# A change to a kernel

A Trainium2 kernel in Tile for eight cores. Each change is traced through the code before it is run; then its result is given, and at the end why.

## The inputs

From the reference program:

~~~python
kernel_name = 'mk_decoder_postln_d1_seqx_r8_867dbf'
~~~

The reference program's inputs, by name, type and shape, before any split over the cores:

~~~text
x: bfloat16 [64, 64, 128]
ctx_1024: bfloat16 [64, 64, 128]
L0_attn_W_in: bfloat16 [512, 128]
L0_attn_conv_w: bfloat16 [256, 1, 3]
L0_attn_conv_b: bfloat16 [256]
L0_attn_W_dt: bfloat16 [256, 256]
L0_attn_A_proj: bfloat16 [256, 256]
L0_attn_B_proj: bfloat16 [256, 256]
L0_attn_C_proj: bfloat16 [256, 256]
L0_attn_W_out: bfloat16 [128, 256]
L0_xattn_ln_m_g: bfloat16 [128]
L0_xattn_ln_m_b: bfloat16 [128]
L0_xattn_ln_l_g: bfloat16 [128]
L0_xattn_ln_l_b: bfloat16 [128]
L0_xattn_Wq: bfloat16 [128, 1024]
L0_xattn_Wkv: bfloat16 [128, 2048]
L0_xattn_Wout: bfloat16 [1024, 128]
L0_ffn_router_w: bfloat16 [32, 128]
L0_ffn_router_bias: bfloat16 [32]
L0_ffn_gate_w: bfloat16 [32, 128, 128]
L0_ffn_up_w: bfloat16 [32, 128, 128]
L0_ffn_down_w: bfloat16 [32, 128, 128]
L0_ffn_sgate_w: bfloat16 [512, 128]
L0_ffn_sup_w: bfloat16 [512, 128]
L0_ffn_sdown_w: bfloat16 [128, 512]
~~~

## The kernel

This version passes the check below. Lines that stand in the diff are not repeated here, as marked.

~~~python
from contextlib import ExitStack
import concourse.bass as bass
from concourse import mybir
from concourse.masks import make_identity
BF = mybir.dt.bfloat16
F32 = mybir.dt.float32
# ... lines 7 to 12 stand in the diff
E = 32
EPS = 1e-5
def input_shard_spec():
    return {
        "x": (ALL, None, None),
        "ctx_1024": (ALL, None, None),
        "L0_xattn_Wq": (None, ALL),
        "L0_xattn_Wout": (ALL, None),
        "L0_ffn_gate_w": (ALL, None, None),
        "L0_ffn_up_w": (ALL, None, None),
        "L0_ffn_down_w": (ALL, None, None),
    }
def kernel(tc, ins, outs):
# ... lines 26 to 32 stand in the diff
    pid = SY.partition_id()
    con = st.enter_context(tc.tile_pool(name="con", bufs=1))
    wk = st.enter_context(tc.tile_pool(name="wk", bufs=2))
    psp = st.enter_context(tc.tile_pool(name="psp", bufs=6, space=bass.MemoryType.PSUM))
    psacc = st.enter_context(tc.tile_pool(name="psacc", bufs=2, space=bass.MemoryType.PSUM))
    cnt = [0]
    def C(shape, dt=BF):
        cnt[0] += 1
        return con.tile(shape, dt, name=f"c{cnt[0]}", tag=f"c{cnt[0]}")
    def W(shape, tag, dt=BF, bufs=None):
        cnt[0] += 1
        kw = {} if bufs is None else {"bufs": bufs}
        return wk.tile(shape, dt, name=f"{tag}{cnt[0]}", tag=tag, **kw)
    def PS(shape, dt=F32):
        cnt[0] += 1
        return psp.tile(list(shape), dt, name=f"ps{cnt[0]}", tag="ps")
    x_sb = C([P, 4, P])
    SY.dma_start(out=x_sb[:], in_=ins["x"].rearrange("(t b) s d -> (b s) t d", b=2))
    win_sb = C([P, 4, P])
# ... lines 52 to 150 stand in the diff
    def m_soft(h):
        ps = PS((P, 2, 256))
        for rc in range(2):
            for dc in range(2):
                T.matmul(ps[:, rc, :], lhsT=wdtT[:, 2 * dc + rc, :], rhs=u[h][:, dc, :], start=(dc == 0), stop=(dc == 1))
        dl[h] = C([P, 2, 256])
        S.activation(dl[h][:], ps[:], ACT.Softplus)
# ... lines 158 to 236 stand in the diff
        ps = PS((P, 2, P))
        T.matmul(ps[:, 0, :], lhsT=qkvT[hs, 0, :], rhs=qkvT[hs, 1, :], start=True, stop=True)
        T.matmul(ps[:, 1, :], lhsT=qkvT[hs, 2, :], rhs=wout_sb[hs, :], start=True, stop=True)
        V.tensor_copy(mine[:, h:4:2, :], ps[:])
# ... lines 241 to 329 stand in the diff
        lg = W([P, 2, E], "lg", F32)
        V.tensor_tensor(lg[:], psr[:], rb_sb[:].unsqueeze(1).to_broadcast([P, 2, E]), ALU.add)
        top = W([P, 2, 8], "top", F32)
        for t in range(2):
# ... lines 334 to 342 stand in the diff
        V.tensor_tensor(em[:], ex[:], msk[:], ALU.mult)
        ss = W([P, 2], "ss", F32)
        V.tensor_reduce(ss[:], em[:], AX.X, ALU.add)
        V.scalar_tensor_tensor(ss[:], zs[:], 1e-12, ss[:], ALU.mult, ALU.max)
        V.reciprocal(ss[:], ss[:])
        wgt = W([P, 2, E], "wgt")
        V.tensor_tensor(wgt[:], em[:], ss[:].unsqueeze(2).to_broadcast([P, 2, E]), ALU.mult)
        psw = PS((E, 2, P), BF)
        for t in range(2):
            T.transpose(psw[:, t, :], wgt[:, t, :], idb[:])
        wT = W([E, 256], "wT")
        V.tensor_copy(wT[:], psw[:].rearrange("p t k -> p (t k)"))
        SY.dma_start(out=wd[h][:, :], in_=wT[:])
        for q in range(4):
            SY.dma_start(out=wbc[h][:, 8 * q:8 * q + 8, :], in_=wd[h][8 * q:8 * q + 8, :].unsqueeze(0).to_broadcast([P, 8, 256]))
# ... lines 358 to 373 stand in the diff
            T.matmul(pg[:, j, :], lhsT=ws[j][0], rhs=x2T[h][:], start=True, stop=True)
        for j in range(2):
            T.matmul(pu[:, j, :], lhsT=ws[j][1], rhs=x2T[h][:], start=True, stop=True)
        sg = W([P, 2, 256], "sg", bufs=4)
# ... lines 378 to 429 stand in the diff
~~~

## The check

Each version is built for the chip and then run in the instruction-level simulator with its race detector on. The run must end, and the outputs must be finite and agree with the reference within bounds. A version can fail by a data race, a semaphore race, a deadlock, NaN or inf, wrong values, a read of memory that it has not written, or a refusal by the build. The simulator fills memory that was never written with NaN and refuses most reads of bytes that still belong to an earlier tile. Tile gives a tile its slot at its first write; tiles of one tag take their slots in the order in which the code first writes them, while other ready work may be reordered; a deadlock over slots is found when the kernel is built.

## Change 1, to the kernel above

~~~diff
--- before.py
+++ after.py
@@ -7,6 +7,7 @@
 ACT = mybir.ActivationFunctionType
 ALU = mybir.AluOpType
 AX = mybir.AxisListType
+ET = mybir.EngineType
 ALL = ("core_a", "core_b", "hbm")
 GROUPS = [list(range(8))]
 P = 128
@@ -26,7 +27,7 @@
     nc = tc.nc
     with ExitStack() as st:
         st.enter_context(nc.allow_low_precision("bf16 pipeline"))
-        st.enter_context(tc.manual_schedule(engines={mybir.EngineType.Activation}))
+        st.enter_context(tc.manual_schedule(engines={ET.Activation, ET.DVE, ET.PE, ET.Pool}))
         _body(tc, nc, ins, outs, st)
 def _body(tc, nc, ins, outs, st):
     V, S, G, T, SY = nc.vector, nc.scalar, nc.gpsimd, nc.tensor, nc.sync
@@ -52,99 +53,104 @@
     S.dma_start(out=win_sb[:], in_=ins["L0_attn_W_in"].rearrange("(c p) i -> p c i", p=P))
     cw_sb = C([P, 2, 3])
     SY.dma_start(out=cw_sb[:], in_=ins["L0_attn_conv_w"].rearrange("(c p) o k -> p c (o k)", p=P))
-    cbr = C([1, 2, P])
-    G.dma_start(out=cbr[:], in_=ins["L0_attn_conv_b"].rearrange("(o c p) -> o c p", o=1, p=P))
     wdt_sb = C([P, 2, 256])
     S.dma_start(out=wdt_sb[:], in_=ins["L0_attn_W_dt"].rearrange("(c p) i -> p c i", p=P))
     a_sb = C([P, 2, 256])
     SY.dma_start(out=a_sb[:], in_=ins["L0_attn_A_proj"].rearrange("(c p) i -> p c i", p=P))
     b_sb = C([P, 2, 256])
     S.dma_start(out=b_sb[:], in_=ins["L0_attn_B_proj"].rearrange("(c p) i -> p c i", p=P))
+    S.preload_act_table_set("natural_log_exp_and_others")
+    idb = C([P, P])
+    make_identity(nc, idb[:])
+    cbr = C([1, 2, P])
+    G.dma_start(out=cbr[:], in_=ins["L0_attn_conv_b"].rearrange("(o c p) -> o c p", o=1, p=P))
     wqkv_sb = C([P, 3, P])
     SY.dma_start(out=wqkv_sb[:, 0, :], in_=ins["L0_xattn_Wq"][:, :])
     SY.dma_start(out=wqkv_sb[:, 1, :], in_=ins["L0_xattn_Wkv"][:, bass.ds(pid * P, P)])
     SY.dma_start(out=wqkv_sb[:, 2, :], in_=ins["L0_xattn_Wkv"][:, bass.ds(pid * P + 1024, P)])
     wout_sb = C([P, P])
     SY.dma_start(out=wout_sb[:], in_=ins["L0_xattn_Wout"][:, :])
+    ctx_sb = C([P, 4, P])
+    cx = ins["ctx_1024"].rearrange("(t b) s d -> s t b d", b=2)
+    SY.dma_start(out=ctx_sb[0:64, :, :], in_=cx[:, :, 1, :])
+    SY.dma_start(out=ctx_sb[64:128, :, :], in_=cx[:, :, 0, :])
+    moe_sb = C([P, 12, P])
+    for i, n in enumerate(["gate_w", "up_w", "down_w"]):
+        SY.dma_start(out=moe_sb[:, 4 * i:4 * i + 4, :], in_=ins["L0_ffn_" + n].rearrange("e h d -> h e d"))
     c_sb = C([P, 2, 256])
     SY.dma_start(out=c_sb[:], in_=ins["L0_attn_C_proj"].rearrange("(c p) i -> p c i", p=P))
     wo_sb = C([P, 256])
     SY.dma_start(out=wo_sb[:], in_=ins["L0_attn_W_out"][:, :])
-    ctx_sb = C([P, 4, P])
-    cx = ins["ctx_1024"].rearrange("(t b) s d -> s t b d", b=2)
-    SY.dma_start(out=ctx_sb[0:64, :, :], in_=cx[:, :, 1, :])
-    SY.dma_start(out=ctx_sb[64:128, :, :], in_=cx[:, :, 0, :])
     gb_sb = C([P, 4, P])
     for i, n in enumerate(["ln_m_g", "ln_m_b", "ln_l_g", "ln_l_b"]):
         G.dma_start(out=gb_sb[:, i, :], in_=ins["L0_xattn_" + n][:].unsqueeze(0).to_broadcast([P, P]))
-    moe_sb = C([P, 12, P])
-    for i, n in enumerate(["gate_w", "up_w", "down_w"]):
-        SY.dma_start(out=moe_sb[:, 4 * i:4 * i + 4, :], in_=ins["L0_ffn_" + n].rearrange("e h d -> h e d"))
-    rw_sb = C([E, P])
-    SY.dma_start(out=rw_sb[:], in_=ins["L0_ffn_router_w"][:, :])
-    rb_sb = C([P, E])
-    G.dma_start(out=rb_sb[:], in_=ins["L0_ffn_router_bias"][:].unsqueeze(0).to_broadcast([P, E]))
     sg_sb = C([P, 4, P])
     SY.dma_start(out=sg_sb[:], in_=ins["L0_ffn_sgate_w"].rearrange("(c p) d -> p c d", p=P))
     su_sb = C([P, 4, P])
     SY.dma_start(out=su_sb[:], in_=ins["L0_ffn_sup_w"].rearrange("(c p) d -> p c d", p=P))
     sd_sb = C([P, 512])
     SY.dma_start(out=sd_sb[:], in_=ins["L0_ffn_sdown_w"][:, :])
-    idb = C([P, P])
-    make_identity(nc, idb[:])
+    rw_sb = C([E, P])
+    SY.dma_start(out=rw_sb[:], in_=ins["L0_ffn_router_w"][:, :])
+    rb_sb = C([P, E])
+    G.dma_start(out=rb_sb[:], in_=ins["L0_ffn_router_bias"][:].unsqueeze(0).to_broadcast([P, E]))
     onesb = C([P, 256])
     V.memset(onesb[:], 1.0)
     xTp = C([P, 8, 66])
     V.memset(xTp[:], 0.0)
-    idf = C([P, P], F32)
-    V.tensor_copy(idf[:], idb[:])
+    dA = [C([P, 8, 64], F32) for _ in range(2)]
+    ux = [C([P, 8, 65]) for _ in range(2)]
     smask = C([P, 8, 65])
+    for h in range(2):
+        G.memset(dA[h][:, :, 0:1], 0.0)
+        G.memset(ux[h][:, :, 0:1], 1.0)
     G.memset(smask[:], 1.0)
     G.memset(smask[:, :, 0:1], 0.0)
-    dA = [C([P, 8, 64], F32) for _ in range(2)]
-    ux = [C([P, 8, 65]) for _ in range(2)]
-    for h in range(2):
-        G.memset(dA[h][:], 0.0)
-        G.memset(ux[h][:], 1.0)
-    pbl = C([P, 2])
-    G.partition_broadcast(pbl[:], onesb[0:1, 0:2], channels=P)
-    cwf = C([P, 2, 3], F32)
-    V.tensor_copy(cwf[:], cw_sb[:])
-    def transp(out_sb, srcs, eng, np_in=P):
-        n = len(srcs)
-        ps = PS((P, n, np_in), BF)
+    etile = C([P, 1], F32)
+    G.memset(etile[:], 2.718281828459045)
+    nhalf = C([P, 1], F32)
+    G.memset(nhalf[:], -0.5)
+    psw = PS((P, 256))
+    for i in range(14):
+        T.matmul(psw[:], lhsT=onesb[:, 0:P], rhs=onesb[:], start=True, stop=True)
+    def tr_mm(srcs, np_in=P):
+        ps = PS((P, len(srcs), np_in), BF)
         for i, s in enumerate(srcs):
             T.transpose(ps[:, i, :], s, idb[:np_in, :np_in])
-        (V.tensor_copy if eng == "v" else S.copy)(out_sb, ps[:])
-    S.preload_act_table_set("natural_log_exp_and_others")
+        return ps
+    def ev(eng, out, in_):
+        (V.tensor_copy if eng == "v" else S.copy)(out, in_)
+    cwf = C([P, 2, 3], F32)
+    for h in range(2):
+        psx = tr_mm([x_sb[:, 2 * h + t, :] for t in range(2)])
+        V.tensor_copy(xTp[:, 4 * h:4 * h + 4, 1:65], psx[:].rearrange("p t (b s) -> p (t b) s", b=2))
+    V.tensor_copy(cwf[:], cw_sb[:])
+    wc = C([P, 2, 3, P])
+    wc2 = C([P, 3, P])
+    for k in range(3):
+        V.tensor_scalar(wc[:, 0, k, :], win_sb[:, 0, :], cwf[:, 0, k:k + 1], None, ALU.mult)
+    for k in range(3):
+        S.activation(wc2[:, k, :], win_sb[:, 1, :], ACT.Copy, scale=cwf[:, 1, k:k + 1])
+    winT = [C([P, 3, P]), C([P, 3, P]), C([P, 2, P])]
+    p0 = tr_mm([win_sb[:, 2, :], win_sb[:, 3, :]])
+    p1 = tr_mm([wc[:, 0, k, :] for k in range(3)])
+    p2 = tr_mm([wc2[:, k, :] for k in range(3)])
+    ev("v", winT[2][:], p0[:])
+    ev("v", winT[0][:], p1[:])
+    ev("s", winT[1][:], p2[:])
     ea_sb = C([P, 2, 256])
-    for h in range(2):
-        psx = PS((P, 2, P), BF)
-        for t in range(2):
-            T.transpose(psx[:, t, :], x_sb[:, 2 * h + t, :], idb[:])
-        V.tensor_copy(xTp[:, 4 * h:4 * h + 4, 1:65], psx[:].rearrange("p t (b s) -> p (t b) s", b=2))
-    wc = C([P, 2, 3, P])
-    for c in range(2):
-        for k in range(3):
-            V.tensor_scalar(wc[:, c, k, :], win_sb[:, c, :], cwf[:, c, k:k + 1], None, ALU.mult)
-    winT = C([P, 8, P])
-    transp(winT[:, 0:3, :], [wc[:, 0, k, :] for k in range(3)], "v")
-    transp(winT[:, 3:6, :], [wc[:, 1, k, :] for k in range(3)], "v")
     S.activation(ea_sb[:], a_sb[:], ACT.Exp)
-    transp(winT[:, 6:8, :], [win_sb[:, 2, :], win_sb[:, 3, :]], "s")
-    def sq(out_sb, w, eng):
-        transp(out_sb, [w[:, dc, rc * P:(rc + 1) * P] for rc in range(2) for dc in range(2)], eng)
+    S.preload_act_table_set("silu_and_others")
+    def sq(w):
+        return [w[:, dc, rc * P:(rc + 1) * P] for rc in range(2) for dc in range(2)]
     wdtT, aT, bT, woT = C([P, 4, P]), C([P, 4, P]), C([P, 4, P]), C([P, 2, P])
-    sq(wdtT[:], wdt_sb, "v")
-    sq(aT[:], ea_sb, "s")
-    sq(bT[:], b_sb, "s")
     u, z, dl, dBu, xs, ds, zd, y = ([None, None] for _ in range(8))
+    psu = [None, None]
     def m_silu(h):
         ps = PS((P, 2, 256))
-        xx = xTp[:, 4 * h:4 * h + 4, :]
         for c in range(2):
             for k in range(3):
-                T.matmul(ps[:, c, :], lhsT=winT[:, 3 * c + k, :], rhs=xx[:, :, k:k + 64], start=(k == 0), stop=False)
+                T.matmul(ps[:, c, :], lhsT=winT[c][:, k, :], rhs=xTp[:, 4 * h:4 * h + 4, k:k + 64], start=(k == 0), stop=False)
             T.matmul(ps[:, c, :], lhsT=cbr[0:1, c, :], rhs=onesb[0:1, :], start=False, stop=True)
         u[h] = C([P, 2, 256])
         S.activation(u[h][:], ps[:], ACT.Silu)
@@ -158,79 +164,109 @@
     def m_z(h):
         ps = PS((P, 2, 256))
         for c in range(2):
-            T.matmul(ps[:, c, :], lhsT=winT[:, 6 + c, :], rhs=xTp[:, 4 * h:4 * h + 4, 1:65], start=True, stop=True)
+            T.matmul(ps[:, c, :], lhsT=winT[2][:, c, :], rhs=xTp[:, 4 * h:4 * h + 4, 1:65], start=True, stop=True)
         z[h] = C([P, 2, 256])
-        S.copy(z[h][:], ps[:])
+        ev("v", z[h][:], ps[:])
+    pab = [None, None]
     def m_ab(h):
         pa, pb = PS((P, 2, 256)), PS((P, 2, 256))
-        for w, ps in ((aT, pa), (bT, pb)):
+        for w, ps in ((bT, pb), (aT, pa)):
             for dc in range(2):
                 for rc in range(2):
                     T.matmul(ps[:, dc, :], lhsT=w[:, 2 * rc + dc, :], rhs=dl[h][:, rc, :], start=(rc == 0), stop=(rc == 1))
         S.activation(dA[h][:, :, 1:64], pa[:].rearrange("p c (b s) -> p (c b) s", s=64)[:, :, 1:64], ACT.Exp, scale=-1.0)
-        dBu[h] = W([P, 2, 256], "pr", F32, bufs=4)
-        V.tensor_tensor(dBu[h][:], pb[:], u[h][:], ALU.mult)
+        pab[h] = pb
+    def m_dbu(h):
+        dBu[h] = W([P, 2, 256], "pr", F32, bufs=6)
+        V.tensor_tensor(dBu[h][:], pab[h][:], u[h][:], ALU.mult)
+    def m_scan(h):
         xs[h] = C([P, 2, 256])
         V.tensor_tensor_scan(xs[h][:].rearrange("p c f -> p (c f)"), dA[h][:].rearrange("p r s -> p (r s)"),
                              dBu[h][:].rearrange("p c f -> p (c f)"), 0.0, ALU.mult, ALU.add)
+    def m_ux(h):
         V.tensor_tensor(ux[h][:, :, 1:65], u[h][:].rearrange("p c (b s) -> p (c b) s", s=64),
                         xs[h][:].rearrange("p c (b s) -> p (c b) s", s=64), ALU.mult)
+    def m_dscan(h):
         ds[h] = C([P, 8, 65])
         V.tensor_tensor_scan(ds[h][:].rearrange("p r s -> p (r s)"), smask[:].rearrange("p r s -> p (r s)"),
                              ux[h][:].rearrange("p r s -> p (r s)"), 0.0, ALU.mult, ALU.add)
         zd[h] = C([P, 2, 256])
         V.tensor_tensor(zd[h][:].rearrange("p c (b s) -> p (c b) s", s=64), ds[h][:, :, 1:65],
                         z[h][:].rearrange("p c (b s) -> p (c b) s", s=64), ALU.mult)
-    def ln_stats(src, name, extra=False):
-        st6 = W([P, 2, 6], "st6", F32)
-        mv = W([P, 2, 2], "mv", F32)
-        for t in range(2):
+    pc = [None, None]
+    def m_c(h):
+        pc[h] = PS((P, 2, 256))
+        for rc in range(2):
+            for dc in range(2):
+                T.matmul(pc[h][:, rc, :], lhsT=c_sb[:, dc, rc * P:(rc + 1) * P], rhs=xs[h][:, dc, :], start=(dc == 0), stop=(dc == 1))
+    po = [None, None]
+    def m_y(h):
+        y[h] = C([P, 2, 256])
+        V.tensor_tensor(y[h][:], pc[h][:], zd[h][:], ALU.mult)
+    def m_out(h):
+        po[h] = PS((P, 2, P))
+        for t in range(2):
+            T.matmul(po[h][:, t, :], lhsT=xc[h][:, t, :], rhs=idb[:], start=True, stop=False)
+            for rc in range(2):
+                T.matmul(po[h][:, t, :], lhsT=y[h][:, rc, t * P:(t + 1) * P], rhs=woT[:, rc, :], start=False, stop=(rc == 1))
+    def bn(src, n, name):
+        st6 = W([P, n, 6], f"st6{n}", F32)
+        mv = W([P, n, 2], f"mv{n}", F32)
+        for t in range(n):
             V.bn_stats(st6[:, t, :], src[:, t, :])
-        for t in range(2):
+        for t in range(n):
             V.bn_aggr(mv[:, t, :], st6[:, t, :])
-        n = 2 if extra else 1
-        ve = W([P, n, 2], "ve", F32)
-        rs = W([P, n, 2], "rs", F32)
-        V.tensor_scalar(ve[:, 0, :], mv[:, :, 1], EPS, None, ALU.add)
-        if extra:
-            V.tensor_scalar(ve[:, 1, :], mv[:, :, 1], 1.0 + EPS, EPS * EPS, ALU.mult, ALU.add)
+        return mv
+    def rs_act(mv):
+        ve = W([P, 2], "ve", F32)
+        rs = W([P, 2], "rs", F32)
+        V.tensor_scalar(ve[:], mv[:, :, 1], EPS, None, ALU.add)
         S.activation(ve[:], ve[:], ACT.Ln)
         S.activation(rs[:], ve[:], ACT.Exp, scale=-0.5)
-        return mv, rs
+        return rs
+    def rs_pool(mv):
+        ve = W([P, 2], "ve", F32)
+        rs = W([P, 2], "rs", F32)
+        V.tensor_scalar(ve[:], mv[:, :, 1], EPS, None, ALU.add)
+        G.tensor_tensor(rs[:], ve[:], nhalf[:].to_broadcast([P, 2]), ALU.pow)
+        return rs
     KV = [C([P, 2, 2, P]) for _ in range(2)]
     kvT = [C([P, 4, P]) for _ in range(2)]
     x1 = [C([P, 2, P], F32) for _ in range(2)]
-    def m_out(h):
-        ps = PS((P, 2, 256))
-        y[h] = C([P, 2, 256])
-        for rc in range(2):
-            for dc in range(2):
-                T.matmul(ps[:, rc, :], lhsT=c_sb[:, dc, rc * P:(rc + 1) * P], rhs=xs[h][:, dc, :], start=(dc == 0), stop=(dc == 1))
-        V.tensor_tensor(y[h][:], ps[:], zd[h][:], ALU.mult)
-        po = PS((P, 2, P))
-        xx = xTp[:, 4 * h:4 * h + 4, 1:65]
-        for t in range(2):
-            T.matmul(po[:, t, :], lhsT=xc[h][:, t, :], rhs=idb[:], start=True, stop=False)
-            for rc in range(2):
-                T.matmul(po[:, t, :], lhsT=y[h][:, rc, t * P:(t + 1) * P], rhs=woT[:, rc, :], start=False, stop=(rc == 1))
-        mv, rs = ln_stats(po, f"a{h}", True)
-        t1 = W([P, 2, P], "t1", F32)
-        for t in range(2):
-            V.scalar_tensor_tensor(t1[:, t, :], po[:, t, :], mv[:, t, 0:1], gb_sb[:, 2, :], ALU.subtract, ALU.mult)
-        for t in range(2):
-            V.scalar_tensor_tensor(KV[h][0:64, t, 0, :], t1[0:64, t, :], rs[0:64, 1, t:t + 1], gb_sb[0:64, 3, :], ALU.mult, ALU.add)
-            V.scalar_tensor_tensor(KV[h][64:128, t, 1, :], t1[64:128, t, :], rs[64:128, 1, t:t + 1], gb_sb[64:128, 3, :], ALU.mult, ALU.add)
-        for t in range(2):
-            V.tensor_scalar(x1[h][:, t, :], po[:, t, :], mv[:, t, 0:1], rs[:, 0, t:t + 1], ALU.subtract, ALU.mult)
+    def m_ln(h):
+        mv = bn(po[h], 2, "a")
+        ve = W([P, 2, 2], "ve2", F32)
+        rs = W([P, 2, 2], "rs2", F32)
+        nb = W([P, 2, 2], "nb2", F32)
+        V.tensor_scalar(ve[:, 1, :], mv[:, :, 1], 1.0 + EPS, EPS * EPS, ALU.mult, ALU.add)
+        V.tensor_scalar(ve[:, 0, :], mv[:, :, 1], EPS, None, ALU.add)
+        S.activation(ve[:], ve[:], ACT.Ln)
+        S.activation(rs[:], ve[:], ACT.Exp, scale=-0.5)
+        for k in range(2):
+            V.scalar_tensor_tensor(nb[:, k, :], mv[:, :, 0], -1.0, rs[:, k, :], ALU.mult, ALU.mult)
+        n = W([P, 2, P], "nrm")
+        for t in range(2):
+            S.activation(n[:, t, :], po[h][:, t, :], ACT.Identity, scale=rs[:, 1, t:t + 1], bias=nb[:, 1, t:t + 1])
+        ng = W([P, 2, P], "nrmg")
+        V.tensor_tensor(ng[:], n[:], gb_sb[:, 2:3, :].to_broadcast([P, 2, P]), ALU.mult)
+        V.tensor_tensor(KV[h][0:64, :, 0, :], ng[0:64], gb_sb[0:64, 3:4, :].to_broadcast([64, 2, P]), ALU.add)
+        V.tensor_tensor(KV[h][64:128, :, 1, :], ng[64:128], gb_sb[64:128, 3:4, :].to_broadcast([64, 2, P]), ALU.add)
+        for t in range(2):
+            S.activation(x1[h][:, t, :], po[h][:, t, :], ACT.Identity, scale=rs[:, 0, t:t + 1], bias=nb[:, 0, t:t + 1])
         KVb = KV[h][:].rearrange("p t k d -> p (t k) d")
-        transp(kvT[h][:], [KVb[:, b, :] for b in range(4)], "v")
-    xc = [C([P, 2, P]) for _ in range(2)]
-    for h in range(2):
-        G.tensor_copy(xc[h][:].rearrange("p t (b s) -> p (t b) s", b=2), xTp[:, 4 * h:4 * h + 4, 1:65])
-    for h in range(2):
-        m_silu(h)
+        ps = tr_mm([KVb[:, b, :] for b in range(4)])
+        ev("v", kvT[h][:], ps[:])
+    p0 = tr_mm(sq(wdt_sb))
+    ev("v", wdtT[:], p0[:])
+    m_silu(0)
+    m_silu(1)
     qkvT = C([P, 3, P])
-    transp(qkvT[:], [wqkv_sb[:, i, :] for i in range(3)], "v")
+    p0 = tr_mm([wqkv_sb[:, i, :] for i in range(3)])
+    ev("v", qkvT[:], p0[:])
+    p0 = tr_mm(sq(b_sb))
+    ev("v", bT[:], p0[:])
+    p0 = tr_mm(sq(ea_sb))
+    ev("v", aT[:], p0[:])
     mine = C([P, 4, P])
     for h in range(2):
         hs = slice(64 * h, 64 * h + 64)
@@ -241,89 +277,124 @@
     mn = C([P, 8, 4, P])
     emine = C([P, 12, P])
     eall = C([P, 8, 12, P])
-    for h in range(2):
-        m_soft(h)
-    for h in range(2):
-        m_z(h)
+    m_soft(0)
+    m_soft(1)
     S.preload_act_table_set("natural_log_exp_and_others")
-    transp(woT[:], [wo_sb[:, 0:P], wo_sb[:, P:2 * P]], "v")
-    for h in range(2):
-        m_ab(h)
-    for i in range(3):
-        transp(emine[:, 4 * i:4 * i + 4, :], [moe_sb[:, j, :] for j in range(4 * i, 4 * i + 4)], "s")
+    m_z(0)
+    m_ab(0)
+    m_z(1)
+    cmv = bn(ctx_sb, 4, "c")
+    xc = [C([P, 2, P]) for _ in range(2)]
     with tc.collective(replica_groups=GROUPS, shared_outs=[mn[:], eall[:]], sems=2) as cc:
         i0 = cc.remote_dma_broadcast_einops(mn[:], mine[:], remote_sem=cc.sems[0], repeat="R p k f -> S p R k f")
+        for h in range(2):
+            G.tensor_copy(xc[h][:].rearrange("p t (b s) -> p (t b) s", b=2), xTp[:, 4 * h:4 * h + 4, 1:65])
+        m_dbu(0)
+        m_scan(0)
+        m_ab(1)
+        m_ux(0)
+        m_c(0)
+        m_dscan(0)
+        crs = C([P, 4], F32)
+        cve = C([P, 4], F32)
+        G.tensor_scalar(cve[:], cmv[:, :, 1], EPS, None, ALU.add)
+        G.tensor_tensor(crs[:], cve[:], nhalf[:].to_broadcast([P, 4]), ALU.pow)
+        cn = C([P, 4, P])
+        for t in range(4):
+            G.tensor_scalar(cn[:, t, :], ctx_sb[:, t, :], cmv[:, t, 0:1], crs[:, t:t + 1], ALU.subtract, ALU.mult)
+        cg = C([P, 4, P])
+        for h in range(2):
+            G.tensor_tensor(cg[:, 2 * h:2 * h + 2, :], cn[:, 2 * h:2 * h + 2, :], gb_sb[:, 0:1, :].to_broadcast([P, 2, P]), ALU.mult)
+            G.tensor_tensor(KV[h][0:64, :, 1, :], cg[0:64, 2 * h:2 * h + 2, :], gb_sb[0:64, 1:2, :].to_broadcast([64, 2, P]), ALU.add)
+            G.tensor_tensor(KV[h][64:128, :, 0, :], cg[64:128, 2 * h:2 * h + 2, :], gb_sb[64:128, 1:2, :].to_broadcast([64, 2, P]), ALU.add)
+        for i in range(3):
+            p0 = tr_mm([moe_sb[:, j, :] for j in range(4 * i, 4 * i + 4)])
+            ev("s", emine[:, 4 * i:4 * i + 4, :], p0[:])
         i1 = cc.remote_dma_broadcast_einops(eall[:], emine[:], remote_sem=cc.sems[1], repeat="R p k f -> S p R k f")
         cc.wait_inc(cc.sems[0], i0, acquire=[mn[:]])
         cc.wait_inc(cc.sems[1], i1, acquire=[eall[:]])
-    for h in range(2):
-        mv, rs = ln_stats(ctx_sb[:, 2 * h:2 * h + 2, :], f"c{h}")
-        cn = W([P, 2, P], "cn", F32)
-        for t in range(2):
-            V.scalar_tensor_tensor(cn[:, t, :], ctx_sb[:, 2 * h + t, :], mv[:, t, 0:1], gb_sb[:, 0, :], ALU.subtract, ALU.mult)
-            V.scalar_tensor_tensor(KV[h][0:64, t, 1, :], cn[0:64, t, :], rs[0:64, 0, t:t + 1], gb_sb[0:64, 1, :], ALU.mult, ALU.add)
-            V.scalar_tensor_tensor(KV[h][64:128, t, 0, :], cn[64:128, t, :], rs[64:128, 0, t:t + 1], gb_sb[64:128, 1, :], ALU.mult, ALU.add)
+    pbl = C([P, 2])
+    G.partition_broadcast(pbl[:], onesb[0:1, 0:2], channels=P)
+    p0 = tr_mm([wo_sb[:, 0:P], wo_sb[:, P:2 * P]])
+    ev("s", woT[:], p0[:])
+    m_y(0)
+    m_dbu(1)
     m_out(0)
+    m_ln(0)
     qM = [C([P, 16, 256]) for _ in range(2)]
     x2 = [C([P, 2, P], F32) for _ in range(2)]
     pat = [None, None]
-    def a_q(h):
+    at = {}
+    def a_q(h, rng):
         latT = kvT[h][:].rearrange("p (t b) (c j) -> p t (b c) j", b=2, c=2)[:, :, 0:4:3, :]
-        for i in range(8):
+        for i in rng:
             ps = PS((P, 2, 256))
             for j in range(2):
                 T.matmul(ps[:, j, :], lhsT=mn[:, i, j, :], rhs=latT, start=True, stop=True)
-            (V.tensor_copy if i % 2 else S.copy)(qM[h][:, 2 * i:2 * i + 2, :], ps[:])
-    def a_core(h, t):
-        KVb = KV[h][:].rearrange("p t k d -> p (t k) d")
-        pk = W([P, 16, 2, 64], "pk")
+            ev("v" if i % 2 else "s", qM[h][:, 2 * i:2 * i + 2, :], ps[:])
+    def a_s(h, t):
         psl = PS((P, 512))
-        prs = []
-        for bb in range(2):
-            b = 2 * t + bb
-            pr = W([P, 2, 512], "pr", bufs=4)
-            for j in range(2):
+        pr = [W([P, 2, 512], "pr", bufs=6) for _ in range(2)]
+        for j in range(2):
+            for bb in range(2):
+                b = 2 * t + bb
                 ps = PS((P, 512))
                 T.matmul(ps[:], lhsT=kvT[h][:, b, :], rhs=qM[h][:, 8 * j:8 * j + 8, 64 * b:64 * b + 64], start=True, stop=True)
-                S.activation(pr[:, j, :], ps[:], ACT.Exp, scale=0.125)
+                S.activation(pr[bb][:, j, :], ps[:], ACT.Exp, scale=0.125)
+        for j in range(2):
+            for bb in range(2):
                 g = 2 * bb + j
-                T.matmul(psl[32 * g:32 * g + 32, :], lhsT=onesb[:, 0:32], rhs=pr[:, j, :], start=True, stop=True, tile_position=(0, 32 * g))
-            prs.append(pr)
+                T.matmul(psl[32 * g:32 * g + 32, :], lhsT=onesb[:, 0:32], rhs=pr[bb][:, j, :], start=True, stop=True, tile_position=(0, 32 * g))
+        at[h, t] = [psl, pr, None]
+    def a_n(h, t):
+        psl, pr, _ = at[h, t]
         Ls = W([P, 512], "Ls", F32)
         Rb = W([P, 512], "Rb")
         S.activation(Ls[:], psl[:], ACT.Ln)
         S.activation(Rb[:], Ls[:], ACT.Exp, scale=-1.0)
+        rbc = []
+        for g in range(4):
+            r = W([P, 512], "rbc", bufs=8)
+            G.partition_broadcast(r[:], Rb[32 * g:32 * g + 1, :], channels=P)
+            rbc.append(r)
+        at[h, t][2] = rbc
+    def a_p(h, t):
+        _, pr, rbc = at[h, t]
+        KVb = KV[h][:].rearrange("p t k d -> p (t k) d")
+        pk = W([P, 16, 2, 64], "pk")
         for bb in range(2):
-            b = 2 * t + bb
             for j in range(2):
-                g = 2 * bb + j
-                rbc = W([P, 512], "rbc", bufs=4)
-                G.partition_broadcast(rbc[:], Rb[32 * g:32 * g + 1, :], channels=P)
                 ps = PS((P, 512))
-                T.matmul(ps[:], lhsT=KVb[:, b, :], rhs=prs[bb][:, j, :], start=True, stop=True)
+                T.matmul(ps[:], lhsT=KVb[:, 2 * t + bb, :], rhs=pr[bb][:, j, :], start=True, stop=True)
                 V.tensor_tensor(pk[:, 8 * j:8 * j + 8, bb, :], ps[:].rearrange("p (h s) -> p h s", s=64),
-                                rbc[:].rearrange("p (h s) -> p h s", s=64), ALU.mult)
+                                rbc[2 * bb + j][:].rearrange("p (h s) -> p h s", s=64), ALU.mult)
+        at[h, t] = pk
+    def a_o(h, t):
         if t == 0:
             pat[h] = psacc.tile([P, 2, P], F32, name=f"pat{h}", tag="acc")
         for hd in range(16):
-            T.matmul(pat[h][:, t, :], lhsT=pk[:, hd, :, :], rhs=mn[:, hd // 2, 2 + hd % 2, :], start=(hd == 0), stop=(hd == 15))
-    def a_ln(h):
+            T.matmul(pat[h][:, t, :], lhsT=at[h, t][:, hd, :, :], rhs=mn[:, hd // 2, 2 + hd % 2, :], start=(hd == 0), stop=(hd == 15))
+    def a_ln(h, rsf):
         r2 = W([P, 2, P], "r2", F32)
         V.tensor_tensor(r2[:], pat[h][:], x1[h][:], ALU.add)
-        mv, rs = ln_stats(r2, f"b{h}")
-        for t in range(2):
-            V.tensor_scalar(x2[h][:, t, :], r2[:, t, :], mv[:, t, 0:1], rs[:, 0, t:t + 1], ALU.subtract, ALU.mult)
+        mv = bn(r2, 2, "b")
+        rs = rsf(mv)
+        for t in range(2):
+            V.tensor_scalar(x2[h][:, t, :], r2[:, t, :], mv[:, t, 0:1], rs[:, t:t + 1], ALU.subtract, ALU.mult)
     rwT = C([P, E], F32)
+    idf = C([P, P], F32)
     x2T = [C([P, 256]) for _ in range(2)]
     x2Tf = [C([P, 256], F32) for _ in range(2)]
     wbc = [C([P, E, 256]) for _ in range(2)]
     wd = [nc.dram_tensor(f"wdram{h}", [E, 256], BF) for h in range(2)]
-    def router(h):
+    rt = {}
+    def r_x(h):
         ps = PS((P, 2, P))
         for t in range(2):
             T.transpose(ps[:, t, :], x2[h][:, t, :], idf[:])
         V.tensor_copy(x2Tf[h][:], ps[:].rearrange("p t k -> p (t k)"))
         V.tensor_copy(x2T[h][:], ps[:].rearrange("p t k -> p (t k)"))
+    def r_top(h, pool):
         psr = PS((P, 2, E))
         for t in range(2):
             T.matmul(psr[:, t, :], lhsT=x2Tf[h][:, t * P:(t + 1) * P], rhs=rwT[:], start=True, stop=True)
@@ -334,9 +405,15 @@
             V.max(top[:, t, :], lg[:, t, :])
         ex = W([P, 2, E], "ex", F32)
         V.tensor_tensor(ex[:], lg[:], top[:, :, 0:1].to_broadcast([P, 2, E]), ALU.subtract)
-        S.activation(ex[:], ex[:], ACT.Exp)
+        if pool:
+            G.tensor_tensor(ex[:], etile[:].unsqueeze(2).to_broadcast([P, 2, E]), ex[:], ALU.pow)
+        else:
+            S.activation(ex[:], ex[:], ACT.Exp)
         msk = W([P, 2, E], "msk", F32)
         V.tensor_tensor(msk[:], lg[:], top[:, :, 3:4].to_broadcast([P, 2, E]), ALU.is_ge)
+        rt[h] = ex, msk
+    def r_w(h):
+        ex, msk = rt[h]
         zs = W([P, 2], "zs", F32)
         V.tensor_reduce(zs[:], ex[:], AX.X, ALU.add)
         em = W([P, 2, E], "em", F32)
@@ -358,16 +435,13 @@
     sgT, suT, sdT = C([P, 4, P]), C([P, 4, P]), C([P, 4, P])
     acc = [None, None]
     NST = 2 + E // 2
+    hhs = {}
     def step_weights(e):
         if e < 4:
             return sgT[:, e, :], suT[:, e, :], sdT[:, e, :]
         r, k = divmod(e - 4, 4)
         return eall[:, r, k, :], eall[:, r, 4 + k, :], eall[:, r, 8 + k, :]
-    def moe_step(h, i):
-        if i == 0:
-            acc[h] = psacc.tile([P, 2, P], F32, name=f"acc{h}", tag="acc")
-            for j in range(2):
-                T.matmul(acc[h][:, j, :], lhsT=x2Tf[h][:, j:256:2], rhs=idf[:], start=(j == 0), stop=False, skip_group_check=True)
+    def m_up(h, i):
         ws = [step_weights(2 * i), step_weights(2 * i + 1)]
         pg, pu = PS((P, 2, 256)), PS((P, 2, 256))
         for j in range(2):
@@ -378,52 +452,120 @@
         S.activation(sg[:], pg[:], ACT.Silu)
         hh = W([P, 2, 256], "hh", bufs=8)
         if i % 2:
-            us = W([P, 2, 256], "us", bufs=4)
+            us = W([P, 2, 256], "us", bufs=3)
             S.copy(us[:], pu[:])
             V.tensor_tensor(hh[:], us[:], sg[:], ALU.mult)
         else:
             V.tensor_tensor(hh[:], pu[:], sg[:], ALU.mult)
-        hw = hh
+        hhs[h, i] = hh
+    def m_w(h, i, pool):
         if i >= 2:
-            hw = W([P, 2, 256], "hw", bufs=4)
-            (G if i % 3 == 0 else V).tensor_tensor(hw[:], hh[:], wbc[h][:, 2 * i - 4:2 * i - 2, :], ALU.mult)
+            hw = W([P, 2, 256], "hw", bufs=5)
+            (G if pool else V).tensor_tensor(hw[:], hhs[h, i][:], wbc[h][:, 2 * i - 4:2 * i - 2, :], ALU.mult)
+            hhs[h, i] = hw
+    def m_down(h, i):
+        if i == 0:
+            acc[h] = psacc.tile([P, 2, P], F32, name=f"acc{h}", tag="acc")
+            for j in range(2):
+                T.matmul(acc[h][:, j, :], lhsT=x2Tf[h][:, j:256:2], rhs=idf[:], start=(j == 0), stop=False, skip_group_check=True)
         last = i == NST - 1
         for k in range(2):
             for j in range(2):
-                T.matmul(acc[h][:, j, :], lhsT=hw[:, k, j:256:2], rhs=ws[k][2], start=False, stop=(last and k == 1), skip_group_check=True)
+                T.matmul(acc[h][:, j, :], lhsT=hhs[h, i][:, k, j:256:2], rhs=step_weights(2 * i + k)[2],
+                         start=False, stop=(last and k == 1), skip_group_check=True)
     def finish(h):
-        mv, rs = ln_stats(acc[h], f"d{h}")
+        mv = bn(acc[h], 2, "d")
+        rs = rs_pool(mv)
         fin = C([P, 2, P])
         for t in range(2):
-            V.tensor_scalar(fin[:, t, :], acc[h][:, t, :], mv[:, t, 0:1], rs[:, 0, t:t + 1], ALU.subtract, ALU.mult)
+            V.tensor_scalar(fin[:, t, :], acc[h][:, t, :], mv[:, t, 0:1], rs[:, t:t + 1], ALU.subtract, ALU.mult)
         fall = W([P, 8, 2, P], "pk")
         with tc.collective(replica_groups=GROUPS, shared_outs=[fall[:]], sems=1) as cc:
             i0 = cc.remote_dma_broadcast_einops(fall[:], fin[:], remote_sem=cc.sems[0], repeat="R p k f -> S p R k f")
             cc.wait_inc(cc.sems[0], i0, acquire=[fall[:]])
         ov = outs[0].rearrange("b s d -> (b s) d").rearrange("(r h p j) d -> h p r (j d)", r=8, h=2, j=2)
         SY.dma_start(out=ov[h], in_=fall[:].rearrange("p r j d -> p r (j d)"))
-    a_q(0)
-    a_core(0, 0)
+    a_q(0, range(4))
+    m_scan(1)
+    a_q(0, range(4, 8))
+    m_ux(1)
+    m_c(1)
+    a_s(0, 0)
+    m_dscan(1)
+    m_y(1)
+    a_n(0, 0)
     m_out(1)
-    a_core(0, 1)
-    transp(sgT[:], [sg_sb[:, i, :] for i in range(4)], "v")
-    transp(suT[:], [su_sb[:, i, :] for i in range(4)], "v")
-    transp(sdT[:], [sd_sb[:, i * P:(i + 1) * P] for i in range(4)], "v")
-    transp(rwT[:], [rw_sb[:]], "v", np_in=E)
-    a_q(1)
-    a_ln(0)
-    a_core(1, 0)
-    router(0)
-    a_core(1, 1)
-    for i in range(6):
-        moe_step(0, i)
-    a_ln(1)
-    router(1)
-    for i in range(6, NST):
-        moe_step(0, i)
-    for i in range(4):
-        moe_step(1, i)
+    a_s(0, 1)
+    m_ln(1)
+    a_n(0, 1)
+    a_p(0, 0)
+    a_q(1, range(4))
+    a_o(0, 0)
+    a_q(1, range(4, 8))
+    a_p(0, 1)
+    a_s(1, 0)
+    a_o(0, 1)
+    V.tensor_copy(idf[:], idb[:])
+    p0 = PS((P, E), BF)
+    T.transpose(p0[:], rw_sb[:], idb[:E, :E])
+    ev("v", rwT[:], p0[:])
+    a_n(1, 0)
+    a_ln(0, rs_act)
+    a_s(1, 1)
+    r_x(0)
+    r_top(0, False)
+    a_p(1, 0)
+    r_w(0)
+    a_n(1, 1)
+    S.preload_act_table_set("silu_and_others")
+    for w, src in ((sgT, [sg_sb[:, i, :] for i in range(4)]), (suT, [su_sb[:, i, :] for i in range(4)]),
+                   (sdT, [sd_sb[:, i * P:(i + 1) * P] for i in range(4)])):
+        p0 = tr_mm(src)
+        ev("v", w[:], p0[:])
+    a_o(1, 0)
+    m_up(0, 0)
+    m_up(0, 1)
+    a_p(1, 1)
+    plt = C([P, 2], F32)
+    G.tensor_tensor(plt[:], etile[:].to_broadcast([P, 2]), etile[:].to_broadcast([P, 2]), ALU.mult)
+    m_up(0, 2)
+    a_o(1, 1)
+    m_up(0, 3)
+    a_ln(1, rs_pool)
+    m_up(0, 4)
+    m_down(0, 0)
+    m_down(0, 1)
+    nd = [2]
+    def step(h, i, lag, pool):
+        m_up(h, i)
+        while nd[0] <= i - lag:
+            m_w(h, nd[0], pool(nd[0]))
+            if nd[0] - 1 >= 0:
+                m_down(h, nd[0] - 1)
+            nd[0] += 1
+    m_w(0, 2, False)
+    nd[0] = 3
+    step(0, 5, 2, lambda i: False)
+    step(0, 6, 2, lambda i: i % 2)
+    r_x(1)
+    step(0, 7, 2, lambda i: i % 2)
+    r_top(1, True)
+    step(0, 8, 1, lambda i: i % 2)
+    step(0, 9, 1, lambda i: i % 2)
+    r_w(1)
+    for i in range(10, NST):
+        step(0, i, 1, lambda i: i % 2 and i < NST - 2)
+    m_w(0, NST - 1, False)
+    m_up(1, 0)
+    m_down(0, NST - 2)
+    m_up(1, 1)
+    m_down(0, NST - 1)
+    nd[0] = 0
+    step(1, 2, 1, lambda i: i % 2)
     finish(0)
-    for i in range(4, NST):
-        moe_step(1, i)
+    for i in range(3, NST):
+        step(1, i, 1, lambda i: i % 2 and i < NST - 2)
+    m_w(1, NST - 1, False)
+    m_down(1, NST - 2)
+    m_down(1, NST - 1)
     finish(1)
~~~

### Trace

1. The diff, hunk by hunk.
 - `manual_schedule` now names Activation, DVE, PE and Pool, so those queues follow code order.
 - Input loads are reordered; `idb` and `cbr` move up. `idf` and `pbl` move down.
 - `dA` and `ux` get a memset of column 0 only. New constants `etile` and `nhalf`; 14 warm-up matmuls into `psw`.
 - `transp` is split into `tr_mm` and `ev`; new tile `wc2`; `winT` becomes three tiles.
 - `m_ab` and `m_out` are split into `m_ab`, `m_dbu`, `m_scan`, `m_ux`, `m_dscan`, `m_c`, `m_y`, `m_out` and `m_ln`. Tag `pr` goes from 4 to 6 bufs; new tags include `nrm`, `nrmg`, `ve2`, `rs2`, `nb2`.
 - The context LayerNorm moves to Pool with `cve`, `crs`, `cn`, `cg` from `con`.
 - Attention is split into `a_s`, `a_n`, `a_p`, `a_o`; `rbc` goes from 4 to 8 bufs.
 - The router gains a Pool `pow` form. MoE is split into `m_up`, `m_w`, `m_down`; `us` goes from 4 to 3 bufs, `hw` from 4 to 5.

2. Does `dA` hold unwritten columns at the scan? `G.memset(dA[h][:, :, 0:1], 0.0)` covers column 0, and the Exp writes `dA[h][:, :, 1:64]` of 64 columns. `ux` has 65 columns: column 0 from the memset, 1:65 from `m_ux`. Both are covered.

3. Is `KV` fully written? Pool writes `[0:64, :, 1, :]` and `[64:128, :, 0, :]`; `m_ln` writes `[0:64, :, 0, :]` and `[64:128, :, 1, :]`. The four quarters are disjoint and complete before `tr_mm` of `KVb`.

4. Are moved names ready? `V.tensor_copy(idf[:], idb[:])` precedes `a_ln(0)` and `r_x(0)`, the first reader. `rwT` is filled by `ev` before `r_top(0, False)`. `woT` is evacuated before `m_out(0)`. All three hold.

5. LayerNorm arithmetic in `m_ln`: `nb = mean * -1 * rs`, and Identity gives `x*rs + nb`, then `*g`, `+b`. With k=1 this uses the row with `1.0 + EPS`, as before. For `x1` row 0 is used. `etile ** ex` equals exp(ex), and `ve ** -0.5` is the reciprocal root. Values agree.

6. PSUM slots, tag `ps`, 6 banks, plus `acc` with 2, so 8 banks. `m_ab(0)` holds one bank until `m_dbu(0)`. After `m_ab(1)`, the second `pb` is held until `m_dbu(1)`, and `m_c(0)` holds `pc[0]`. Four remain for three `moe_sb` transposes and the `wo_sb` one, each emptied on Activation. In `a_s(0, 0)`, `pc[1]`, `psl` and four score tiles make 6, and Activation drains the scores without needing DVE. In `a_s(0, 1)`, `po[1]` and `psl` leave four. No cycle over `ps` appears.

7. Tag `acc`: order is `pat0`, `pat1`, `acc0`, `acc1`. `acc0` starts in `m_down(0, 0)`, after `a_ln(0)` has read `pat0`. `acc1` follows `a_ln(1)`. Closed.

8. The MoE lag loop. After `m_w(0, 2, False)`, `nd` is 3. `step(0, 5, 2, ...)` gives `m_w` 3 and `m_down` 2, `nd` 4. `step(0, 8, 1, ...)` starts at `nd` 6: `m_w` 6, down 5, `m_w` 7, down 6. `step(0, 17, 1, ...)` gives `m_w` 16, down 15. The tail gives `m_w` 17, down 16, down 17. For h=1, `nd` restarts at 0 and `step(1, 2, ...)` issues only down 0. Every stage is summed once; at most a few `hh` and `hw` tiles live, below 8 and 5.

9. Tag `pr`: `dBu[0]`, `dBu[1]`, then four probability tiles fill 6 slots. The seventh, in `a_s(1, 0)`, needs `dBu[0]`, freed by `m_scan(0)` long before. No hold-up.

10. Growth in SBUF is real: `pr` +4096, `rbc` +4096, `wc2` +768, `cn` and `cg` +2048 against the removed F32 `cn` and `t1` (−4096), `nrm` and `nrmg` +2048, `hw` +1024, `us` −1024. Net is near 9 KB. Does it fit? Bytes per partition in `con`, every tag its own slot:
 - loaded tiles from `x_sb` to `rb_sb` with `idb`: 16972;
 - `onesb` 512, `xTp` 1056, `dA` 4096, `ux` 2080, `smask` 1040: 8784, running 25756;
 - `cwf` 24, `wc` 1536, `wc2` 768, `winT` 2048, `ea_sb` 1024, `wdtT`/`aT`/`bT` 3072, `woT` 512: 8984, running 34740;
 - `u`, `z`, `dl`, `xs`, `zd`, `y` 2048 each, `ds` 2080: 14368, running 49108;
 - `KV`, `kvT`, `x1` 6144; `qkvT` 768, `mine` 1024, `mn` 8192, `emine` 3072, `eall` 24576: running 92884;
 - `xc`, `cn`, `cg` 3072: 95956;
 - `qM` 16384, `x2` 2048, `rwT` 128, `idf` 512, `x2T` 1024, `x2Tf` 2048, `wbc` 32768, `sgT`/`suT`/`sdT` 3072, `fin` 1024: 154964.

11. In `wk`: `pr` 6×2048 = 12288, `pk` 8192, `rbc` 8192, `Ls` and `Rb` 6144, `nrm` and `nrmg` 2048, `r2` 2048, `hh` 8192, `hw` 5120, `us` 3072, `sg` 4096, `lg`/`ex`/`em`/`msk` 2048, `wgt` 256, `wT` 1024. The sum is 62720. The total is 217684 before the small statistics tiles and padding.

12. The Trainium skill's SBUF page gives 224 KiB active per partition with 16 KiB reserved for DMA descriptors, so about 208 KiB. The total exceeds that by about 4,900 bytes. Does the passing version contradict the limit? Undoing step 10 gives about 208.7 KB plus small tiles, which fits under about 212,800 bytes. The limit is therefore consistent with the earlier pass, and the new total lies above it. `con` and `wk` stay open until the end of `_body`, so no pool yields its space.

13. Remaining operands: Pool's new work reads only SBUF, so its PSUM bar is respected. `ALU.pow` on Pool and `ACT.Copy` with a pointer scale are not settled by the Trainium skill.

14. Weighing: dataflow, PSUM slots and the lag loop close. The SBUF total is met at build time, ahead of any run, and does not depend on a schedule. The forecast is a refusal for lack of space; the doubt is whether the descriptor reserve is the full 16 KiB in this build.

Verdict before the run: the build refuses it (chance of passing: 36 in 100).

### Result

The version was refused by the build.

~~~text
ValueError: Not enough space for pool "wk" with 62.25 kb per partition, max_allocated=0 in MemoryType.SB. There was 56.21875 kb per partition left
Pool allocated at kernel.py:44
~~~

## Trying a fix

Steps 10 to 12 found this: "wk" asks 62.25 kb, its sum in step 11 plus small tiles, while 56.21875 kb is left behind "con". A repair must free 6.03125 kb. Early-dead `wc` and `wc2`, and two `pr` slots nothing needs, give 6.25 kb.

~~~diff
--- before.py
+++ after.py
@@ -126,6 +126,6 @@
         V.tensor_copy(xTp[:, 4 * h:4 * h + 4, 1:65], psx[:].rearrange("p t (b s) -> p (t b) s", b=2))
     V.tensor_copy(cwf[:], cw_sb[:])
-    wc = C([P, 2, 3, P])
-    wc2 = C([P, 3, P])
+    wc = W([P, 2, 3, P], "pk")
+    wc2 = W([P, 3, P], "pk")
     for k in range(3):
         V.tensor_scalar(wc[:, 0, k, :], win_sb[:, 0, :], cwf[:, 0, k:k + 1], None, ALU.mult)
@@ -178,5 +178,5 @@
         pab[h] = pb
     def m_dbu(h):
-        dBu[h] = W([P, 2, 256], "pr", F32, bufs=6)
+        dBu[h] = W([P, 2, 256], "pr", F32, bufs=4)
         V.tensor_tensor(dBu[h][:], pab[h][:], u[h][:], ALU.mult)
     def m_scan(h):
@@ -335,5 +335,5 @@
     def a_s(h, t):
         psl = PS((P, 512))
-        pr = [W([P, 2, 512], "pr", bufs=6) for _ in range(2)]
+        pr = [W([P, 2, 512], "pr", bufs=4) for _ in range(2)]
         for j in range(2):
             for bb in range(2):
~~~

`wk` falls to 58.25 kb and the space left rises to 58.46875 kb, a margin of 224 bytes. With four `pr` slots, `a_s(0, 1)` reuses what both scans freed, and `a_s(1, 0)` follows `a_p(0, 0)`. The `pk` slots are free after the transposes of `wc` and `wc2`. Every release stands earlier in code order. The greater risk is a second fault that the refusal hid, in the collective block or Pool's `pow`. Chance of passing: 75 in 100.

The patched version passed the check.

The run confirms that the patched version builds and passes the check; it was not run on a chip. It cures the shortage by placing `wc` and `wc2` in `"pk"` slots and cutting two `"pr"` slots. It gives up the change's `bufs=6`: writes in `a_s(1, 0)` now wait for the last reads of `a_s(0, 0)`'s tiles, in `a_p(0, 0)`. Moving `cn` and `cg` to `"pk"` could supply further space. No run tested either saving alone.

## Why change 1 failed

Every `C` tile in `con` keeps its own slot to the end of `_body`, and `wk` reserves each tag's largest tile times its `bufs`; both must fit together in the 208 KiB that the Trainium skill's SBUF page leaves usable. Before the change, `"pr"` and `"rbc"` at `bufs=4` and the absence of `wc2`, `"nrm"` and `"nrmg"` kept the sum below it.

On a chip. The build refuses this version, so no program exists and nothing reaches a chip.

The trace in hindsight. The forecast was right. Steps 10 to 12 decided it, and their sums recount. Small tiles and 32-byte padding explain the distance between step 12's excess of about 4,900 bytes and the reported one of 6176: 1024 bytes in `wk` and about 300 in `con`. The growth of 8960 bytes recounts too, so the earlier kernel at about 208724 bytes, before its small tiles, did fit.

One detail of step 1 proves false: it says that `cbr` moves up, but its two lines stood right after the load of `cw_sb` and now stand after `b_sb` and `make_identity`, so `cbr` moves down; the verdict does not rest on it. The lag loop, the `ps` and `acc` slots and the `pr` order check against the code. The result answers step 14's doubt: with the full 16 KiB reserved, the count agrees closely with the message. Step 13 left `ALU.pow` on Pool and the pointer scale of `ACT.Copy` open; the patched version keeps both and passes the check.

To carry over. When a restructuring raises `bufs` or adds tiles under tags of their own, add up all SBUF pools that are open at once in bytes, small tiles padded, against about 208 KiB per partition. Near the limit, 32-byte padding and a few 1 KiB tiles can decide it.
